# Expert output stage: in-place residual update in the gathered rows, a three-slot intermediate, and re-based semaphore waits

A Trainium2 kernel in raw Bass, reviewed for correctness before it was run.

## The reference

~~~python
import numpy as np
import jax
import jax.numpy as jnp
def _softmax(x, axis=-1):
    return jax.nn.softmax(x, axis=axis)
def _gelu(x):
    return jax.nn.gelu(x, approximate=True)
def _silu(x):
    return jax.nn.silu(x)
def _sigmoid(x):
    return jax.nn.sigmoid(x)
def _layernorm(x, axis=-1, eps=1e-05):
    m = jnp.mean(x, axis=axis, keepdims=True)
    v = jnp.var(x, axis=axis, keepdims=True)
    return (x - m) / jnp.sqrt(v + eps)
def _scatter_add(tgt, idx, src, axis=0):
    return tgt.at[idx].add(src)
def _segment_sum(src, seg, n):
    return jax.ops.segment_sum(src, seg, n)
kernel_name = 'mk_xattn_ffn_d1_seqx_r4_d99a1c'
def setup_inputs(seed: int=0):
    np.random.seed(seed)
    _w = jnp.asarray
    def _rec_inputs():
        import jax
        import jax.numpy as jnp
        _rk = jax.random.key(seed)
        x = -0.0005207 + 1.001 * jax.random.normal(jax.random.fold_in(_rk, 1), (2, 1024, 256), jnp.float32)
        _lenS = 1024 - jax.random.randint(jax.random.fold_in(_rk, 7), (2,), 0, max(1, 1024 // 4) + 1, jnp.int32)
        _lenS2 = 154 - jax.random.randint(jax.random.fold_in(_rk, 8), (2,), 0, max(1, 154 // 4) + 1, jnp.int32)
        _ctx_1024P = jax.random.normal(jax.random.fold_in(_rk, 11), (2, 16, 256), jnp.float32)
        _ctx_1024c = jax.random.dirichlet(jax.random.fold_in(_rk, 511), 0.3 * jnp.ones((16,), jnp.float32), (2, 154))
        _ctx_1024t = jnp.einsum('bsk,bkd->bsd', _ctx_1024c, _ctx_1024P)
        _ctx_1024t = _ctx_1024t * jax.lax.rsqrt(jnp.mean(jnp.square(_ctx_1024t)) + 1e-12) * 0.953939
        ctx_1024 = 4.13588e-05 + 0.999923 * (_ctx_1024t + 0.3 * jax.random.normal(jax.random.fold_in(_rk, 611), (2, 154, 256), jnp.float32))
        _validS = jnp.arange(1024)[None, :] < _lenS[:, None]
        _validS2 = jnp.arange(154)[None, :] < _lenS2[:, None]
        _causal = jnp.tril(jnp.ones((1024, 1024), dtype=bool))
        mask_BxSxS2_bk0 = jnp.logical_not(jnp.broadcast_to(_validS2[:, None, :], (2, 1024, 154)))
        return (x, ctx_1024, mask_BxSxS2_bk0)
    x, ctx_1024, mask_BxSxS2_bk0 = _rec_inputs()
    def _L0_xattn_setup():
        import jax, jax.numpy as jnp
        import numpy as np
        NUM_HEADS = 16
        def softmax1(attn):
            padded = jnp.pad(attn, ((0, 0), (0, 0), (0, 0), (0, 1)))
            return jax.nn.softmax(padded, axis=-1)[..., :-1]
        key = jax.random.key(seed)
        ks = jax.random.split(key, 7)
        B, N, M, C = (2, 256, 1024, 256)
        x = jax.random.normal(ks[0], (B, N, C), dtype=jnp.float32)
        context = jax.random.normal(ks[1], (B, M, C), dtype=jnp.float32)
        mask = jax.random.randint(ks[2], (B, N, M), 0, 2) > 0
        s = 1.0 / np.sqrt(C)
        Wq = jax.random.normal(ks[3], (C, C), dtype=jnp.float32) * s
        Wkv = jax.random.normal(ks[4], (C, 2 * C), dtype=jnp.float32) * s
        Wproj = jax.random.normal(ks[5], (C, C), dtype=jnp.float32) * s
        bproj = jnp.zeros((C,), dtype=jnp.float32)
        return {'x': x, 'context': context, 'mask': mask, 'Wq': Wq, 'Wkv': Wkv, 'Wproj': Wproj, 'bproj': bproj}
    _L0_xattn_all = _L0_xattn_setup()
    _L0_xattn_in = {k: v for k, v in _L0_xattn_all.items() if k in ('Wq', 'Wkv', 'Wproj', 'bproj')}
    del _L0_xattn_all
    def _L0_ffn_setup():
        import math
        import jax, jax.numpy as jnp
        import numpy as np
        NUM_EXPERTS = 8
        CAPACITY_FACTOR = 1.5
        key = jax.random.key(seed)
        ks = jax.random.split(key, 4)
        B, T, D, F, E = (4, 512, 256, 1024, NUM_EXPERTS)
        scale = 0.02
        return {'x': jax.random.normal(ks[0], (B, T, D), dtype=jnp.float32), 'router_w': jax.random.normal(ks[1], (E, D), dtype=jnp.float32) * scale, 'w1': jax.random.normal(ks[2], (E, D, F), dtype=jnp.float32) * scale, 'b1': jnp.zeros((E, F), dtype=jnp.float32), 'w2': jax.random.normal(ks[3], (E, F, D), dtype=jnp.float32) * scale, 'b2': jnp.zeros((E, D), dtype=jnp.float32)}
    _L0_ffn_all = _L0_ffn_setup()
    _L0_ffn_in = {k: v for k, v in _L0_ffn_all.items() if k in ('router_w', 'w1', 'b1', 'w2', 'b2')}
    del _L0_ffn_all
    return {'x': x, 'ctx_1024': ctx_1024, 'mask_BxSxS2_bk0': mask_BxSxS2_bk0, 'L0_xattn_Wq': _L0_xattn_in['Wq'], 'L0_xattn_Wkv': _L0_xattn_in['Wkv'], 'L0_xattn_Wproj': _L0_xattn_in['Wproj'], 'L0_xattn_bproj': _L0_xattn_in['bproj'], 'L0_ffn_router_w': _L0_ffn_in['router_w'], 'L0_ffn_w1': _L0_ffn_in['w1'], 'L0_ffn_b1': _L0_ffn_in['b1'], 'L0_ffn_w2': _L0_ffn_in['w2'], 'L0_ffn_b2': _L0_ffn_in['b2']}
def reference(x, ctx_1024, mask_BxSxS2_bk0, L0_xattn_Wq, L0_xattn_Wkv, L0_xattn_Wproj, L0_xattn_bproj, L0_ffn_router_w, L0_ffn_w1, L0_ffn_b1, L0_ffn_w2, L0_ffn_b2):
    import jax
    import jax.numpy as jnp
    def _L0_xattn_ref(x, context, mask, Wq, Wkv, Wproj, bproj):
        import jax, jax.numpy as jnp
        import numpy as np
        NUM_HEADS = 16
        def softmax1(attn):
            padded = jnp.pad(attn, ((0, 0), (0, 0), (0, 0), (0, 1)))
            return jax.nn.softmax(padded, axis=-1)[..., :-1]
        B, N, C = x.shape
        M = context.shape[1]
        H = NUM_HEADS
        d = C // H
        scale = d ** (-0.5)
        q = (x @ Wq).reshape(B, N, H, d).transpose(0, 2, 1, 3)
        kv = (context @ Wkv).reshape(B, M, 2, H, d)
        k = kv[:, :, 0].transpose(0, 2, 1, 3)
        v = kv[:, :, 1].transpose(0, 2, 1, 3)
        attn = jnp.einsum('bhnd,bhmd->bhnm', q, k) * scale
        neg = -jnp.finfo(attn.dtype).max
        attn = jnp.where(mask[:, None, :, :], neg, attn)
        attn = softmax1(attn)
        out = jnp.einsum('bhnm,bhmd->bhnd', attn, v)
        out = out.transpose(0, 2, 1, 3).reshape(B, N, C)
        return out @ Wproj + bproj
    def _L0_ffn_ref(x, router_w, w1, b1, w2, b2):
        import math
        import jax, jax.numpy as jnp
        import numpy as np
        NUM_EXPERTS = 8
        CAPACITY_FACTOR = 1.5
        B, T, D = x.shape
        E = router_w.shape[0]
        N = B * T
        C = max(math.ceil(CAPACITY_FACTOR * N / E), 1)
        x_flat = x.reshape(N, D)
        logits = x_flat @ router_w.T
        probs = jax.nn.softmax(logits, axis=-1)
        chosen_e = jnp.argmax(probs, axis=-1)
        chosen_p = jnp.max(probs, axis=-1)
        onehot = jax.nn.one_hot(chosen_e, E, dtype=jnp.float32)
        pos = jnp.take_along_axis(jnp.cumsum(onehot, axis=0), chosen_e[:, None], axis=1)[:, 0] - 1.0
        pos = pos.astype(jnp.int32)
        kept = pos < C
        pos_c = jnp.clip(pos, 0, C - 1)
        buf = jnp.zeros((E, C, D), dtype=x.dtype).at[chosen_e, pos_c].add(x_flat * kept[:, None].astype(x.dtype))
        h = jax.nn.gelu(jnp.einsum('ecd,edf->ecf', buf, w1) + b1[:, None, :], approximate=False)
        eo = jnp.einsum('ecf,efd->ecd', h, w2) + b2[:, None, :]
        y = eo[chosen_e, pos_c] * (chosen_p * kept.astype(x.dtype))[:, None]
        return y.reshape(B, T, D)
    x = x + _L0_xattn_ref(_layernorm(x, axis=-1), ctx_1024, mask_BxSxS2_bk0, L0_xattn_Wq, L0_xattn_Wkv, L0_xattn_Wproj, L0_xattn_bproj)
    x = x + _L0_ffn_ref(_layernorm(x, axis=-1), L0_ffn_router_w, L0_ffn_w1, L0_ffn_b1, L0_ffn_w2, L0_ffn_b2)
    return x
_drawn_inputs = setup_inputs
def setup_inputs(seed=0):
    import zlib
    import numpy as np
    out = dict(_drawn_inputs(seed))
    spreads = {'L0_xattn_bproj': (0.0, 0.1), 'L0_ffn_b1': (0.0, 0.8), 'L0_ffn_b2': (0.0, 0.46)}
    factors = {'L0_ffn_w1': 3.005, 'L0_ffn_w2': 2.817}
    for name, (base, spread) in spreads.items():
        noise = np.random.default_rng([zlib.crc32(name.encode()), seed]).standard_normal(out[name].shape)
        drawn = base * np.exp(spread * noise) if base else spread * noise
        out[name] = jnp.asarray(drawn.astype(out[name].dtype))
    for name, factor in factors.items():
        out[name] = (out[name] * factor).astype(out[name].dtype)
    return out
~~~

## The kernel before

This version passed the check below.

Parts that the change does not touch are left out, as marked.

~~~python
from contextlib import ExitStack
import concourse.bass as bass
from concourse import mybir
F32 = mybir.dt.float32
F32R = mybir.dt.float32r
BF16 = mybir.dt.bfloat16
I32 = mybir.dt.int32
U8 = mybir.dt.uint8
ALU = mybir.AluOpType
ACT = mybir.ActivationFunctionType
AX_X = mybir.AxisListType.X
P = 128
NEG = -1.0e30
EPS = 1e-5
HEADS = 16
STAGES = [
    ("proj", 0), ("keys", 0), ("mask", 0), ("scan", 0), ("proj", 1), ("mask", 1), ("small", 0),
    ("mix", 0), ("keys", 1), ("proj", 2), ("mask", 2), ("fold", 0),
    ("mix", 1), ("proj", 3), ("mask", 3), ("fold", 1),
    ("mix", 2), ("fold", 2), ("mix", 3), ("fold", 3), ("route", 3), ("assign", 0),
]
ROUTE_AT = 8
# ... lines 23 to 57 left out
def build(nc, x, ctx, mask, wq, wkv, wproj, bproj, router, w1, b1, w2, b2, out):
    B, N, D = x.shape
    M = ctx.shape[1]
    H = HEADS
    DH = D // H
    E, _, F = w1.shape
    KC = D // P
    HH = H // KC
    G = H // 2
    CH = 512
    NCH = B * N // CH
    PER_B = N // CH
    TT = CH // P
    T = B * N // P
    MR = M - P
    RP = 32
    MP = P + RP
    UN = 10
    AU = 5
    CAP = max(-(-3 * B * N // (2 * E)), 1)
    JT = CAP // P
    J = E * JT
    FC = F // P
    ROW = D + 4
    NTOK = B * N
    SCALE = float(DH) ** -0.5
    assert D == 256 and NCH == 4 and 0 < MR < RP and CAP % P == 0 and E % 2 == 0 and H * DH == D
    FAR = float(2 * NTOK)
# ... lines 86 to 89 left out
    rows = nc.dram_tensor("rows", [NTOK, ROW], F32, kind="Internal").ap()
# ... lines 91 to 93 left out
    with ExitStack() as stack:
        def make(scope):
            def sb(name, shape, dt=F32):
                return scope.enter_context(nc.sbuf_tensor(name, shape, dt))
            return sb
        sb = make(stack)
        def sem(name):
            return stack.enter_context(nc.semaphore(name))
        bank = [stack.enter_context(nc.psum_tensor(f"bank{i}", [P, 512], F32)) for i in range(8)]
        a_bank, st_bank, o_bank, z_bank, small_bank = bank[0:2], bank[2:4], bank[4], bank[5], bank[6:8]
        t_bank, y_bank, h_bank = bank[0:2], bank[2:4], bank[4:8]
        ident = sb("ident", [P, P])
        xr = sb("xr", [P, T, ROW])
        b1T = sb("b1T", [P, E * FC])
        tok = sb("tok", [P, J])
        tokfar = sb("tokfar", [P, J])
        tok_store = sb("tok_store", [P, J], I32)
        tok_load = sb("tok_load", [P, J], I32)
        w1_sb = [sb("w1_sb0", [P, KC, F])]
        w2_sb = [sb("w2_sb0", [P, FC, D])]
        attention = ExitStack()
        sa = make(attention)
# ... lines 116 to 123 left out
        rT = sa("rT", [P, KC, E])
        b1_sb = sa("b1_sb", [E * FC, P])
        headsel = sa("headsel", [P, HH])
        pairsel = sa("pairsel", [P, 2, P])
# ... lines 128 to 158 left out
        mx = sa("mx", [P, TT, H])
        mxr = sa("mxr", [P, TT, H])
        mxx = sa("mxx", [P, TT, H])
        nmT = sa("nmT", [H, CH], F32R)
        pt = sa("pt", [P, UN, CH])
        rz = sa("rz", [P, CH])
        att = sa("att", [P, KC, CH])
        xn2 = sa("xn2", [P, 2, D])
        xn2T = sa("xn2T", [P, TT, KC, P])
        lg = sa("lg", [P, TT, E])
        lmax = sa("lmax", [P, TT])
        below = sa("below", [P, TT, E])
        lex = sa("lex", [P, TT, E])
        lsum = sa("lsum", [P, TT])
        rank = sa("rank", [P, TT, E])
        best = sa("best", [P, TT])
        onehot = sa("onehot", [P, T, E], BF16)
        cum = sa("cum", [P, T, E])
        ebs = sa("ebs", [P, T, E])
        pos = sa("pos", [P, T])
        jslot = sa("jslot", [P, T])
        over = sa("over", [P, T, JT])
        pslot = sa("pslot", [P, T])
        spare = negm[:, :, :].rearrange("p t m -> p (t m)")
        psel = spare[:, 0:T * P].rearrange("p (t m) -> p t m", t=T)
        what = spare[:, T * P:T * (P + 3 * J)].rearrange("p (t c j) -> p t c j", t=T, c=3)
        jsel = spare[:, T * (P + 3 * J):T * (P + 4 * J)].rearrange("p (t j) -> p t j", t=T)
        slots = sa("slots", [P, 3, J])
        attention.close()
        w1_sb.append(sb("w1_sb1", [P, KC, F]))
        w2_sb.append(sb("w2_sb1", [P, FC, D]))
        xg = sb("xg", [P, J, ROW])
        b2_sb = sb("b2_sb", [P, E, D])
        gn = sb("gn", [P, 2, JT, D])
        gT = sb("gT", [P, 2, KC, CAP])
        hT = sb("hT", [P, FC, CAP])
        y1 = sb("y1", [P, D])
        y2 = sb("y2", [P, JT, D])
        l_x = [sem(f"l_x{c}") for c in range(NCH)]
        l_ctx, l_wq, l_mask, l_small = sem("l_ctx"), sem("l_wq"), sem("l_mask"), sem("l_small")
        l_ks = [sem(f"l_ks{b}") for b in range(B)]
        l_qs = [sem(f"l_qs{i}") for i in range(2)]
        l_max = [sem(f"l_max{i}") for i in range(2)]
        l_rows, l_out, l_b2 = sem("l_rows"), sem("l_out"), sem("l_b2")
        l_w = [sem(f"l_w{s}") for s in range(2)]
        l_gather = [sem(f"l_gather{s}") for s in range(2)]
        l_store = [sem(f"l_store{j}") for j in range(JT)]
        pool_step, dve_step = sem("pool_step"), sem("dve_step")
        consts_made, mask_made, xn_made, rstd_made, xb_made, kdlo_made = (
            sem("consts_made"), sem("mask_made"), sem("xn_made"), sem("rstd_made"), sem("xb_made"), sem("kdlo_made"))
        small_full, small_act, small_dve = sem("small_full"), sem("small_act"), sem("small_dve")
        scan_full, scan_read = sem("scan_full"), sem("scan_read")
        st_full, exp_done, pv_done, att_made = sem("st_full"), sem("exp_done"), sem("pv_done"), sem("att_made")
        stats_made, qhi_made, qlo_made, khi_made, kdhi_made, klo_made = (
            sem("stats_made"), sem("qhi_made"), sem("qlo_made"), sem("khi_made"), sem("kdhi_made"), sem("klo_made"))
        v_made, sel_made, max_made, x1_made, xn2_made = sem("v_made"), sem("sel_made"), sem("max_made"), sem("x1_made"), sem("xn2_made")
        below_made, lex_made, gate_made, onehot_made, what_made, tok_made = (
            sem("below_made"), sem("lex_made"), sem("gate_made"), sem("onehot_made"), sem("what_made"), sem("tok_made"))
        gn_made, t_full, gT_made = sem("gn_made"), sem("t_full"), sem("gT_made")
        h_full, h_made, y_full, y_read, y_made = sem("h_full"), sem("h_made"), sem("y_full"), sem("y_read"), sem("y_made")
        def unit_of(u):
            return (u // 4, u % 4) if u < 8 else (None, u - 8)
        def pv_batch_of(u):
            return min(u // 4, 2)
        def act_count(name):
            return sum(who == "act" for _, who in jobs[:job_at[name] + 1])
        def dve_count(name):
            return sum(who == "dve" for _, who in jobs[:job_at[name] + 1])
        def small(name):
            return small_bank[job_at[name] % 2]
        block = stack.enter_context(nc.Block())
        @block.sync
        def _(sp):
            def load_x(c):
                sp.dma_start(xr[:, c * TT:(c + 1) * TT, 0:D], x_t[:, c * TT:(c + 1) * TT, :]).then_inc(l_x[c], 16)
            def keys(b):
                for half in range(KC):
                    sp.wait_ge(kdhi_made, b * KC + half + 1)
                    sp.wait_ge(kdlo_made, b * KC + half + 1)
                    if b == 0 and half == 0:
                        sp.wait_ge(consts_made, 1)
                    for gg in range(G // KC):
# ... lines 241 to 248 left out
            def proj(c):
                sp.wait_ge(qlo_made, KC * (c + 1))
                if c >= 2:
                    sp.wait_ge(st_full, 2 * UN * (c - 1))
                else:
                    sp.wait_ge(consts_made, 1)
                for g in range(G):
# ... lines 256 to 259 left out
            def maxima(c):
                sp.wait_ge(small_act, act_count(("max", c)))
                if c >= 2:
                    sp.wait_ge(st_full, 2 * UN * (c - 1))
# ... lines 264 to 271 left out
            def load_expert(e, s):
                e_ = bass.ds(e, 1) if not isinstance(e, int) else slice(e, e + 1)
                sp.dma_start(w1_sb[s][:, :, :], w1[e_].rearrange("e (k p) f -> p (e k) f", p=P)).then_inc(l_w[s], 16)
                sp.dma_start(w2_sb[s][:, :, :], w2[e_].rearrange("e (k p) d -> p (e k) d", p=P)).then_inc(l_w[s], 16)
# ... lines 276 to 311 left out
        def _(pool):
# ... lines 313 to 370 left out
            def make_mask(c):
                sl = slice(c * TT, (c + 1) * TT)
                if c == 0:
                    pool.wait_ge(l_mask, 16)
                p.tensor_scalar(negm[:, sl, 0:P], mask_sb[:, sl, 0:P], NEG, None, ALU.mult)
                for i in range(4):
                    ins = p.tensor_scalar(negm[:, sl, P + RP * i:P + RP * i + MR], mask_sb[:, sl, P:M], NEG, None, ALU.mult)
                ins.then_inc(mask_made, 1)
            def proj(c):
                pool.wait_ge(stats_made, c + 1)
                steps.up(p.tensor_scalar(var[:, :], mv[:, :, 1], EPS, None, ALU.add))
                steps.settle()
                steps.up(p.tensor_tensor(rstd[:, :], var[:, :], neghalf[:, :], ALU.pow))
                steps.settle()
                if c:
                    pool.wait_ge(small_full, job_at[("xT", c - 1, KC - 1)] + 1)
                for t in range(TT):
                    ins = p.tensor_scalar(xn[:, t, :], xr[:, c * TT + t, 0:D], mv[:, t, 0:1], rstd[:, t:t + 1],
# ... lines 389 to 392 left out
                if c == 1:
                    make_mask(1)
                    make_mask(2)
                    make_mask(3)
                    pool.wait_ge(l_small, 64)
                for cc in {0: [], 1: [0, 1], 2: [2], 3: [3]}[c]:
                    pool.wait_ge(xn_made, cc + 1)
                    for t in range(cc * TT, (cc + 1) * TT):
                        ins = p.tensor_tensor(xr[:, t, 0:D], xr[:, t, 0:D], bp_sb[:, :], ALU.add)
                    ins.then_inc(xb_made, 1)
            def keys(b):
                for half in range(KC):
                    pool.wait_ge(klo_made, b * KC + half + 1)
                    if b:
                        pool.wait_ge(l_ks[b - 1], 16 * 6 * G)
                    ins = p.tensor_tensor(kd_lo[:, half], k_lo[:, half, :].bitcast(F32).unsqueeze(1).to_broadcast([P, HH, MP]),
                                          headsel[:, :].unsqueeze(2).to_broadcast([P, HH, MP]), ALU.mult)
                    ins.then_inc(kdlo_made, 1)
            def fold(c):
                sl = slice(c * TT, (c + 1) * TT)
                pool.wait_ge(x1_made, c + 1)
                steps.up(p.tensor_scalar(var2[:, :], xr[:, sl, D + 1], EPS, None, ALU.add))
                steps.settle()
                p.tensor_tensor(xr[:, sl, D + 1], var2[:, :], neghalf[:, :], ALU.pow).then_inc(rstd_made, 1)
            make_consts()
            for stage, c in STAGES:
                if stage == "proj":
                    proj(c)
                if stage == "keys":
                    keys(c)
                if stage == "scan":
                    make_late_consts()
                if stage == "fold":
                    fold(c)
            pool.wait_ge(tok_made, 1)
            pool.wait_ge(l_rows, 16 * NCH)
            def gather(e):
                if e >= 2:
                    pool.wait_ge(l_gather[e % 2], 16 * JT * (e // 2))
                for j in range(JT * e, JT * (e + 1)):
                    p.indirect_dma_start(xg[:, j, :], None, rows, bass.IndirectOffsetOnAxis(ap=tok_load[:, j:j + 1], axis=0),
                                         bounds_check=NTOK - 1, oob_is_err=False).then_inc(l_gather[e % 2], 16)
            gather(0)
            gather(1)
            pool.wait_ge(l_out, 16 * NCH)
            for e in range(E):
                if e + 2 < E:
                    gather(e + 2)
                for j in range(JT):
                    pool.wait_ge(y_made, JT * e + j + 1)
                    p.indirect_dma_start(out_rows, bass.IndirectOffsetOnAxis(ap=tok_store[:, JT * e + j:JT * e + j + 1], axis=0),
                                         y2[:, j, :], None, bounds_check=NTOK - 1, oob_is_err=False).then_inc(l_store[j], 16)
            for j in range(JT):
                pool.wait_ge(l_store[j], 16 * E)
        @block.tensor
        def _(pe):
            mm, tr = nc.tensor.matmul, nc.tensor.transpose
            def open_small(name):
                n = job_at[name]
                if n >= 2:
                    before = jobs[n - 2][0]
                    if jobs[n - 2][1] == "act":
                        pe.wait_ge(small_act, act_count(before))
                    else:
                        pe.wait_ge(small_dve, dve_count(before))
                return small(name)
            def proj(c):
                pe.wait_ge(xn_made, c + 1)
                if c == 0:
                    pe.wait_ge(consts_made, 1)
                for k in range(KC):
                    ps = open_small(("xT", c, k))
                    for t in range(TT):
                        ins = tr(ps[:, t * P:(t + 1) * P], xn[:, t, k * P:(k + 1) * P], ident[:, :])
                    ins.then_inc(small_full, 1)
                if c == 0:
                    pe.wait_ge(l_wq, 16)
                pe.wait_ge(small_act, act_count(("xT", c, KC - 1)))
                for half in range(KC):
                    ps = open_small(("q", c, half))
                    for k in range(KC):
                        ins = mm(ps[:, :], wq_sb[:, k, half * P:(half + 1) * P], xT[:, k, :], start=(k == 0), stop=(k == KC - 1))
                    ins.then_inc(small_full, 1)
            def keys(b):
                if b == 0:
                    pe.wait_ge(l_ctx, 48)
                ps = open_small(("ctxT", b))
                for k in range(KC):
# ... lines 481 to 504 left out
            def scan(c, i):
# ... lines 506 to 515 left out
                if u < 4:
                    half, h4 = divmod(u, 2)
                    m_ = negm[:, c * TT + t, 0:P].unsqueeze(1).to_broadcast([P, 4, P])
                    mm(ps[:, :], identb[:, :], m_, start=True, stop=False)
                    ins = mm(ps[:, :], q_hi[:, half, tok_], kd_hi[:, half, 4 * h4:4 * h4 + 4, 0:P], start=False, stop=True)
                else:
                    m_ = negm[:, c * TT + t, P:MP].unsqueeze(1).to_broadcast([P, H, RP])
                    mm(ps[:, :], identb[:, :], m_, start=True, stop=False)
                    for half in range(KC):
                        ins = mm(ps[:, half * HH * RP:(half + 1) * HH * RP], q_hi[:, half, tok_],
                                 kd_hi[:, half, :, P:MP], start=False, stop=(half == KC - 1))
                ins.then_inc(scan_full, 1)
            def maxima(c):
                pe.wait_ge(max_made, c + 1)
                ps = open_small(("max", c))
                for t in range(TT):
                    ins = tr(ps[0:H, t * P:(t + 1) * P], mxx[:, t, :], ident[:, :])
# ... lines 533 to 613 left out
            def turn_small():
# ... lines 615 to 619 left out
                ps = open_small(("b1T",))
                tr(ps[:, 0:E * FC], b1_sb[:, :], ident[0:E * FC, 0:E * FC]).then_inc(small_full, 1)
            def assign():
                pe.wait_ge(onehot_made, NCH)
# ... lines 624 to 657 left out
            def turn(e, s):
                for j in range(JT):
# ... lines 660 to 663 left out
                    for k in range(KC):
                        ins = tr(ps[:, k * P:(k + 1) * P], gn[:, s, j, k * P:(k + 1) * P], ident[:, :])
                    ins.then_inc(t_full, 1)
            def expert(it, s, last):
                e = it * 2 + s
                pe.wait_ge(l_w[s], it * 32 + 32)
                pe.wait_ge(gT_made, e * JT + (JT + 2))
                for f in range(FC):
                    pe.wait_ge(h_made, e * FC + (f + 1))
                    ps = h_bank[f % 4]
                    for k in range(KC):
                        ins = mm(ps[:, 0:CAP], w1_sb[s][:, k, f * P:(f + 1) * P], gT[:, s, k, :], start=(k == 0), stop=(k == KC - 1))
                    ins.then_inc(h_full, 1)
                if not last:
                    turn(e + 1, 1 - s)
                for j in range(JT):
                    if j == 0:
                        pe.wait_ge(h_made, e * FC + (FC + 4))
                    pe.wait_ge(y_read, e * JT + (j + 1))
                    ps = y_bank[(JT * s + j) % 2]
                    for f in range(FC):
                        ins = mm(ps[:, 0:D], hT[:, f, j * P:(j + 1) * P], w2_sb[s][:, f, :], start=(f == 0), stop=(f == FC - 1))
                    ins.then_inc(y_full, 1)
            turn(0, 0)
            with pe.Fori(0, E // 2 - 1) as it:
                expert(it, 0, False)
                expert(it, 1, False)
            expert(E // 2 - 1, 0, False)
            expert(E // 2 - 1, 1, True)
        @block.scalar
        def _(act):
            a = nc.scalar
            def full(name):
                act.wait_ge(small_full, job_at[name] + 1)
                return small(name)
            def proj(c):
                if c:
                    act.wait_ge(small_full, job_at[("q", c - 1, KC - 1)] + 1)
                for k in range(KC):
                    ps = full(("xT", c, k))
                    a.activation(xT[:, k, :], ps[:, :], ACT.Copy).then_inc(small_act, 1)
                for half in range(KC):
                    ps = full(("q", c, half))
                    if c and half == 0:
                        act.wait_ge(scan_full, TT * AU * c)
                        act.wait_ge(l_qs[(c - 1) % 2], 16 * 3 * G * ((c - 1) // 2 + 1))
                        act.wait_ge(qlo_made, KC * c)
                    a.activation(q_hi[:, half, :], ps[:, :], ACT.Copy).then_inc(qhi_made, 1)
            def keys(b):
                ps = full(("ctxT", b))
                if b:
                    act.wait_ge(small_full, job_at[("vr", b - 1)] + 1)
                a.activation(ctxT[:, :, 0:M], ps[:, 0:KC * MP].rearrange("p (k m) -> p k m", k=KC)[:, :, 0:M],
                             ACT.Copy).then_inc(small_act, 1)
                for half in range(KC):
                    ps = full(("k", b, half))
                    if b:
                        act.wait_ge(kdhi_made, KC * b)
                        act.wait_ge(klo_made, KC * b)
                    a.activation(k_hi[:, half, :], ps[:, 0:MP], ACT.Copy).then_inc(khi_made, 1)
            def turn_mask(c):
                ps = full(("maskT", c))
                if c >= 2:
                    act.wait_ge(st_full, 2 * UN * (c - 1))
                a.activation(maskT[c % 2][:, :, :].rearrange("p r n -> p (r n)"), ps[:, :].bitcast(BF16), ACT.Copy).then_inc(small_act, 1)
            def maxima(c):
                ps = full(("max", c))
                if c:
                    act.wait_ge(l_max[(c - 1) % 2], 16 * G * ((c - 1) // 2 + 1))
                a.activation(nmT[:, :], ps[0:H, :], ACT.Copy, scale=-1.0).then_inc(small_act, 1)
            def exponentials(c, i):
                n = 2 * UN * c + i
                hf, u = divmod(n, UN)
                act.wait_ge(st_full, n + 1)
                if hf:
                    act.wait_ge(pv_done, 3 * (hf - 1) + pv_batch_of(u) + 1)
                a.activation(pt[:, n % UN, :], st_bank[n % 2][:, :], ACT.Exp, scale=SCALE).then_inc(exp_done, 1)
            def route(c):
                for t in range(TT):
                    ps = full(("nT", c, t))
                    if c and t == 0:
                        act.wait_ge(small_full, job_at[("logits", c - 1)] + 1)
                    a.activation(xn2T[:, t, :, :].rearrange("p k n -> p (k n)"), ps[:, 0:D], ACT.Copy).then_inc(small_act, 1)
                act.wait_ge(below_made, c + 1)
                a.activation(lex[:, :, :], below[:, :, :], ACT.Exp).then_inc(lex_made, 1)
            for stage, c in STAGES:
                if stage == "proj":
                    proj(c)
                if stage == "keys":
                    keys(c)
                if stage == "mask":
                    turn_mask(c)
                if stage == "scan":
                    maxima(c)
                if stage == "small":
                    ps = full(("rT",))
                    a.activation(rT[:, :, :].rearrange("p k e -> p (k e)"), ps[:, 0:KC * E], ACT.Copy).then_inc(small_act, 1)
                    ps = full(("b1T",))
                    a.activation(b1T[:, :], ps[:, 0:E * FC], ACT.Copy).then_inc(small_act, 1)
                if stage == "mix":
                    for i in range(2 * UN):
                        exponentials(c, i)
                        if c and i == ROUTE_AT:
                            route(c - 1)
                    if c < NCH - 1:
                        maxima(c + 1)
                if stage == "route":
                    route(c)
            def turned(e, s):
                for j in range(JT):
                    act.wait_ge(t_full, JT * e + j + 1)
                    if j == 0:
                        act.wait_ge(h_full, (e - 1) * FC if not isinstance(e, int) else max(e - 1, 0) * FC)
                    a.activation(gT[:, s, :, j * P:(j + 1) * P], t_bank[(JT * s + j) % 2][:, 0:D].rearrange("p (k n) -> p k n", k=KC),
                                 ACT.Copy).then_inc(gT_made, 1)
            def expert(it, s, last):
                e = it * 2 + s
                for f in range(FC):
                    act.wait_ge(h_full, e * FC + (f + 1))
                    a.activation(hT[:, f, :], h_bank[f % 4][:, 0:CAP], ACT.Gelu, bias=b1T[:, bass.ds(e * FC + f, 1)]
                                 if not isinstance(e, int) else b1T[:, e * FC + f:e * FC + f + 1]).then_inc(h_made, 1)
                if not last:
                    turned(e + 1, 1 - s)
            act.sem_inc(h_made, 4)
            act.sem_inc(gT_made, 2)
            turned(0, 0)
            with act.Fori(0, E // 2 - 1) as it:
                expert(it, 0, False)
                expert(it, 1, False)
            expert(E // 2 - 1, 0, False)
            expert(E // 2 - 1, 1, True)
        @block.vector
        def _(dve):
            steps = Count(dve, dve_step)
            v = nc.vector
            def full(name):
                dve.wait_ge(small_full, job_at[name] + 1)
                return small(name)
            def proj(c):
                dve.wait_ge(l_x[c], 16)
                if c:
                    dve.wait_ge(xn_made, c)
                for t in range(TT):
                    steps.up(v.bn_stats(stats[:, t, :], xr[:, c * TT + t, 0:D]))
                steps.settle()
                for t in range(TT):
                    ins = v.bn_aggr(mv[:, t, :], stats[:, t, :])
                ins.then_inc(stats_made, 1)
                for half in range(KC):
                    ps = full(("q", c, half))
                    dve.wait_ge(qhi_made, KC * c + half + 1)
                    if c and half == 0:
                        dve.wait_ge(l_qs[(c - 1) % 2], 16 * 3 * G * ((c - 1) // 2 + 1))
                    v.tensor_tensor(q_lo[:, half, :], ps[:, :], q_hi[:, half, :].bitcast(F32), ALU.subtract).then_inc(qlo_made, 1)
                    dve.wait_ge(qlo_made, KC * c + half + 1)
                    dve.engine_nop().then_inc(small_dve, 1)
            def keys(b):
                for half in range(KC):
# ... lines 822 to 828 left out
                    if b:
                        dve.wait_ge(scan_full, TT * AU * PER_B * b)
                        dve.wait_ge(l_ks[b - 1], 16 * 6 * G)
                    else:
                        dve.wait_ge(consts_made, 1)
                    v.tensor_tensor(kd_hi[:, half], k_hi[:, half, :].bitcast(F32).unsqueeze(1).to_broadcast([P, HH, MP]),
# ... lines 835 to 857 left out
            def scan(c, i):
                t, u = divmod(i, AU)
                n = c * TT * AU + i
                dve.wait_ge(scan_full, n + 1)
                if i == 0 and c:
                    dve.wait_ge(max_made, c)
                if u < 4:
                    v.tensor_reduce(mx[:, t, 4 * u:4 * u + 4], a_bank[n % 2][:, :].rearrange("p (h m) -> p h m", h=4),
                                    AX_X, ALU.max).then_inc(scan_read, 1)
                else:
                    v.tensor_reduce(mxr[:, t, :], a_bank[n % 2][:, :].rearrange("p (h m) -> p h m", h=H),
                                    AX_X, ALU.max).then_inc(scan_read, 1)
            def maxima(c):
                dve.wait_ge(scan_read, TT * AU * (c + 1))
                if c:
                    dve.wait_ge(small_full, job_at[("max", c - 1)] + 1)
                v.tensor_tensor(mxx[:, :, :], mx[:, :, :], mxr[:, :, :], ALU.max).then_inc(max_made, 1)
            def divide(c, half):
                hf = 2 * c + half
# ... lines 877 to 884 left out
            def fold(c):
                dve.wait_ge(xb_made, c + 1)
                for t in range(TT):
                    ps = full(("fold", c, t))
                    tt = c * TT + t
                    v.tensor_tensor(xr[:, tt, 0:D], ps[:, 0:D], xr[:, tt, 0:D], ALU.add).then_inc(small_dve, 1)
                dve.wait_ge(small_dve, dve_count(("fold", c, TT - 1)))
                dve.wait_ge(stats_made, min(NCH, c + 3))
# ... lines 893 to 898 left out
            def route(c):
# ... lines 900 to 923 left out
                steps.settle()
                steps.up(v.tensor_reduce(best[:, :], rank[:, :, :], AX_X, ALU.max))
                steps.settle()
                v.tensor_tensor(onehot[:, sl, :], rank[:, :, :], best[:, :].unsqueeze(2).to_broadcast([P, TT, E]),
                                ALU.is_equal).then_inc(onehot_made, 1)
                dve.wait_ge(lex_made, c + 1)
                steps.up(v.tensor_reduce(lsum[:, :], lex[:, :, :], AX_X, ALU.add))
                steps.settle()
                v.reciprocal(xr[:, sl, D + 2], lsum[:, :]).then_inc(gate_made, 1)
            def assign():
# ... lines 934 to 939 left out
                steps.settle()
                steps.up(v.tensor_reduce(pos[:, :], cum[:, :, :], AX_X, ALU.add))
                steps.up(v.tensor_reduce(jslot[:, :], ebs[:, :, :], AX_X, ALU.add))
                steps.settle()
                for m in range(1, JT + 1):
                    steps.up(v.tensor_scalar(over[:, :, m - 1], pos[:, :], float(m * P), None, ALU.is_ge))
                steps.settle()
                for m in range(1, JT + 1):
                    steps.up(v.tensor_tensor(jslot[:, :], jslot[:, :], over[:, :, m - 1], ALU.add))
                    steps.up(v.scalar_tensor_tensor(out=pos[:, :], in0=over[:, :, m - 1], scalar=-float(P) if m < JT else float(NTOK),
                                                    in1=pos[:, :], op0=ALU.mult, op1=ALU.add))
                    steps.settle()
                steps.up(v.tensor_tensor(psel[:, :, :], lane[:, :].unsqueeze(1).to_broadcast([P, T, P]),
# ... lines 953 to 955 left out
                steps.settle()
                steps.up(v.tensor_scalar(what[:, :, 0, :], jsel[:, :, :], part[:, 0:1], None, ALU.mult))
                steps.up(v.tensor_tensor(what[:, :, 1, :], jsel[:, :, :], tileno[:, :, :], ALU.mult))
                steps.up(v.tensor_copy(what[:, :, 2, :], jsel[:, :, :]))
# ... lines 960 to 964 left out
                steps.up(v.scalar_tensor_tensor(out=tok[:, :], in0=slots[:, 1, :], scalar=float(P), in1=slots[:, 0, :],
                                                op0=ALU.mult, op1=ALU.add))
                steps.settle()
                steps.up(v.scalar_tensor_tensor(out=tokfar[:, :], in0=slots[:, 2, :], scalar=-FAR, in1=tok[:, :],
                                                op0=ALU.mult, op1=ALU.add))
                steps.settle()
                steps.up(v.tensor_scalar(tok_store[:, :], tokfar[:, :], FAR, None, ALU.add))
                steps.up(v.tensor_scalar(tok_load[:, :], tokfar[:, :], FAR, float(NTOK - 1), ALU.add, ALU.min))
                steps.settle()
                dve.engine_nop().then_inc(tok_made, 1)
            for stage, c in STAGES:
                if stage == "proj":
                    proj(c)
                if stage == "keys":
                    keys(c)
                    if c:
                        selectors(c)
                if stage == "scan":
                    for i in range(TT * AU):
                        scan(c, i)
                    maxima(c)
                    selectors(0)
                if stage == "mix":
                    for i in range(2 * UN):
                        if c < NCH - 1:
                            scan(c + 1, i)
                        if c and i == ROUTE_AT:
                            route(c - 1)
                        if i == 11:
                            divide(c, 0)
                    if c < NCH - 1:
                        maxima(c + 1)
                    divide(c, 1)
                if stage == "fold":
                    fold(c)
                if stage == "route":
                    route(c)
                if stage == "assign":
                    assign()
            def at(t, e, j):
                return t[:, bass.ds(e * JT + j, 1), :] if not isinstance(e, int) else t[:, e * JT + j:e * JT + j + 1, :]
            def normalise(e, s, uses):
                for j in range(JT):
                    if j == 0:
                        dve.wait_ge(l_gather[s], uses * (16 * JT))
                        if not (isinstance(e, int) and e == 0):
                            dve.wait_ge(t_full, (e - 1) * JT)
                    r = at(xg, e, j)
                    ins = v.tensor_scalar(gn[:, s, j, :], r[:, 0, 0:D], r[:, 0, D:D + 1], r[:, 0, D + 1:D + 2],
                                          ALU.subtract, ALU.mult)
                ins.then_inc(gn_made, 1)
            def expert(it, s, last):
                e = it * 2 + s
                if not last:
                    normalise(e + 1, 1 - s, it + (1 + s))
                for j in range(JT):
                    dve.wait_ge(y_full, e * JT + (j + 1))
                    dve.wait_ge(y_made, e * JT + j)
                    b2_e = b2_sb[:, bass.ds(e, 1), :] if not isinstance(e, int) else b2_sb[:, e:e + 1, :]
                    v.tensor_tensor(y1[:, :], y_bank[(JT * s + j) % 2][:, 0:D], b2_e[:, 0, :], ALU.add).then_inc(y_read, 1)
                    dve.wait_ge(y_read, e * JT + (j + 3))
                    dve.wait_ge(l_store[j], e * 16)
                    r = at(xg, e, j)
                    v.scalar_tensor_tensor(out=y2[:, j, :], in0=y1[:, :], scalar=r[:, 0, D + 2:D + 3], in1=r[:, 0, 0:D],
                                           op0=ALU.mult, op1=ALU.add).then_inc(y_made, 1)
            dve.sem_inc(y_read, 2)
            normalise(0, 0, 1)
            dve.wait_ge(l_b2, 16)
            with dve.Fori(0, E // 2 - 1) as it:
                expert(it, 0, False)
                expert(it, 1, False)
            expert(E // 2 - 1, 0, False)
            expert(E // 2 - 1, 1, True)
_INS = ['x', 'ctx_1024', 'mask_BxSxS2_bk0', 'L0_xattn_Wq', 'L0_xattn_Wkv', 'L0_xattn_Wproj', 'L0_xattn_bproj',
        'L0_ffn_router_w', 'L0_ffn_w1', 'L0_ffn_b1', 'L0_ffn_w2', 'L0_ffn_b2']
_OUTS = [((2, 1024, 256), 'float32')]
def kernel(**inputs):
    import numpy as _np
    import concourse.bacc as _bacc
    from concourse import mybir as _mybir
    from concourse.bass_utils import run_bass_kernel_spmd as _run
    nc = _bacc.Bacc("TRN2", target_bir_lowering=False, num_devices=1)
    arrays, args = {}, []
    for name in _INS:
        a = _np.ascontiguousarray(inputs[name])
        arrays[f"in_{name}_dram"] = a
        args.append(nc.dram_tensor(f"in_{name}_dram", a.shape, _mybir.dt.from_np(a.dtype), kind="ExternalInput").ap())
    for i, (shape, dtype) in enumerate(_OUTS):
        dt = _mybir.dt.from_np(_np.dtype(dtype))
        args.append(nc.dram_tensor(f"out_{i}_dram", shape, dt, kind="ExternalOutput").ap())
    build(nc, *args)
    r = _run(nc, [arrays], core_ids=[0])
    return r.results[0]["out_0_dram"]
~~~

## The change

The change drops the staging buffer `y2`. The gated expert output plus residual is written back over columns 0:D of the gathered row in `xg`, and the scatter DMA reads it from there. `y1` becomes one slot per capacity tile, so the bias add of one tile need not wait for the gated add of the tile just before it. `y_made` starts with a credit of JT to express that three-slot ring, and the vector engine no longer waits for scatter completions. The guards in `turned` and `normalise` are restated as "everything up to the preceding expert is done".

~~~diff
--- before.py
+++ after.py
@@ -191,10 +191,9 @@
         b2_sb = sb("b2_sb", [P, E, D])
         gn = sb("gn", [P, 2, JT, D])
         gT = sb("gT", [P, 2, KC, CAP])
         hT = sb("hT", [P, FC, CAP])
-        y1 = sb("y1", [P, D])
-        y2 = sb("y2", [P, JT, D])
+        y1 = sb("y1", [P, JT, D])
         l_x = [sem(f"l_x{c}") for c in range(NCH)]
         l_ctx, l_wq, l_mask, l_small = sem("l_ctx"), sem("l_wq"), sem("l_mask"), sem("l_small")
         l_ks = [sem(f"l_ks{b}") for b in range(B)]
         l_qs = [sem(f"l_qs{i}") for i in range(2)]
@@ -438,11 +437,11 @@
             for e in range(E):
                 if e + 2 < E:
                     gather(e + 2)
                 for j in range(JT):
-                    pool.wait_ge(y_made, JT * e + j + 1)
+                    pool.wait_ge(y_made, JT * (e + 1) + j + 1)
                     p.indirect_dma_start(out_rows, bass.IndirectOffsetOnAxis(ap=tok_store[:, JT * e + j:JT * e + j + 1], axis=0),
-                                         y2[:, j, :], None, bounds_check=NTOK - 1, oob_is_err=False).then_inc(l_store[j], 16)
+                                         xg[:, JT * e + j, 0:D], None, bounds_check=NTOK - 1, oob_is_err=False).then_inc(l_store[j], 16)
             for j in range(JT):
                 pool.wait_ge(l_store[j], 16 * E)
         @block.tensor
         def _(pe):
@@ -771,10 +770,10 @@
                     route(c)
             def turned(e, s):
                 for j in range(JT):
                     act.wait_ge(t_full, JT * e + j + 1)
-                    if j == 0:
-                        act.wait_ge(h_full, (e - 1) * FC if not isinstance(e, int) else max(e - 1, 0) * FC)
+                    if j == 0 and not (isinstance(e, int) and e == 0):
+                        act.wait_ge(h_full, e * FC)
                     a.activation(gT[:, s, :, j * P:(j + 1) * P], t_bank[(JT * s + j) % 2][:, 0:D].rearrange("p (k n) -> p k n", k=KC),
                                  ACT.Copy).then_inc(gT_made, 1)
             def expert(it, s, last):
                 e = it * 2 + s
@@ -1007,9 +1006,9 @@
                 for j in range(JT):
                     if j == 0:
                         dve.wait_ge(l_gather[s], uses * (16 * JT))
                         if not (isinstance(e, int) and e == 0):
-                            dve.wait_ge(t_full, (e - 1) * JT)
+                            dve.wait_ge(t_full, e * JT)
                     r = at(xg, e, j)
                     ins = v.tensor_scalar(gn[:, s, j, :], r[:, 0, 0:D], r[:, 0, D:D + 1], r[:, 0, D + 1:D + 2],
                                           ALU.subtract, ALU.mult)
                 ins.then_inc(gn_made, 1)
@@ -1018,17 +1017,17 @@
                 if not last:
                     normalise(e + 1, 1 - s, it + (1 + s))
                 for j in range(JT):
                     dve.wait_ge(y_full, e * JT + (j + 1))
-                    dve.wait_ge(y_made, e * JT + j)
+                    dve.wait_ge(y_made, e * JT + (j + 1))
                     b2_e = b2_sb[:, bass.ds(e, 1), :] if not isinstance(e, int) else b2_sb[:, e:e + 1, :]
-                    v.tensor_tensor(y1[:, :], y_bank[(JT * s + j) % 2][:, 0:D], b2_e[:, 0, :], ALU.add).then_inc(y_read, 1)
+                    v.tensor_tensor(y1[:, j, :], y_bank[(JT * s + j) % 2][:, 0:D], b2_e[:, 0, :], ALU.add).then_inc(y_read, 1)
                     dve.wait_ge(y_read, e * JT + (j + 3))
-                    dve.wait_ge(l_store[j], e * 16)
                     r = at(xg, e, j)
-                    v.scalar_tensor_tensor(out=y2[:, j, :], in0=y1[:, :], scalar=r[:, 0, D + 2:D + 3], in1=r[:, 0, 0:D],
+                    v.scalar_tensor_tensor(out=r[:, 0, 0:D], in0=y1[:, j, :], scalar=r[:, 0, D + 2:D + 3], in1=r[:, 0, 0:D],
                                            op0=ALU.mult, op1=ALU.add).then_inc(y_made, 1)
             dve.sem_inc(y_read, 2)
+            dve.sem_inc(y_made, JT)
             normalise(0, 0, 1)
             dve.wait_ge(l_b2, 16)
             with dve.Fori(0, E // 2 - 1) as it:
                 expert(it, 0, False)
~~~

## The check

The check is the build for the chip, then a run in the instruction-level simulator with its race detector on. The run must end, and the outputs must be finite and agree with the reference within bounds. The ways it can end:

A. it passes
B. a data race: two accesses to the same memory (SBUF, PSUM or DRAM) that nothing orders, a PSUM bank conflict among them
C. a semaphore race: a wait that different increments can meet, or an increment or clear that is not ordered with a wait and can change what the wait sees
D. deadlock or hang: instructions wait on each other for ever, whether the build finds the cycle, the simulator stops, or the run times out
E. NaN or inf turns up in an output or on the way
F. wrong values: finite, but they differ from the reference by more than the check allows
G. a read of memory that was never written or still holds another tile's data, or an access out of bounds
H. the build refuses the kernel: no space, an operand or instruction that the hardware rules do not allow, or a check of the builder such as low-precision accumulation
I. the chip stops the program with an error

## The review, before the run

Constants: E=8, CAP=384, JT=3, J=24, FC=8, KC=2, D=256, ROW=260.

**`y1` ring, write after read.** `tensor_tensor` of (e, j) overwrites `y1[:, j, :]`, last read by the `scalar_tensor_tensor` of (e-1, j). That reader is real increment 3(e-1)+j+1 = 3e+j-2 of `y_made`. With `dve.sem_inc(y_made, JT)` it brings the count to 3e+j+1, exactly the value in `dve.wait_ge(y_made, e * JT + (j + 1))`. For e=0 the credit alone meets 1, 2 and 3, and nothing has been read yet.

**`y1`, read after write.** `dve.wait_ge(y_read, e * JT + (j + 3))` with the credit of 2 requires 3e+j+1 real increments, so it covers this tile's own bias add. This line is unchanged.

**In-place write to `xg`.** J=24 slots serve 24 (e, j) pairs, so no slot is gathered into twice. Three earlier accesses matter:
- The gather DMA is complete, because `normalise(e)` waited on `l_gather[s]` earlier in the same stream.
- The read in `normalise(e)` is finished. It leads through `gn_made`, `t_full`, `gT_made` and the matmuls to `y_full`, which the vector engine waits on before this tile.
- The instruction's own read of `r[:, 0, 0:D]` has the same pattern as its output, as in the in-place adds of `fold` and `assign`. The gate at column D+2 is outside the written range.

**Scatter from `xg`.** Pool waits for `JT * (e + 1) + j + 1` = 3 + (3e+j+1), the credit plus this tile's increment. No later write touches that slot, so removing `dve.wait_ge(l_store[j], e * 16)` loses no needed order. The source is `xg[:, JT * e + j, 0:D]`, 256 contiguous elements per partition, the same shape as before.

**DRAM output.** More scatters can be in flight together. Each kept token has one slot, and empty slots carry an out-of-range index (FAR=4096 against a bound of 2047), so no row is written twice. Scatters of different `j` of one expert were already unordered in the passing version.

**`l_store`.** The only wait left is the final one for 16*8=128, the full total. No intermediate wait can be met by a mixture of increments.

**`turned`.** The call for e+1 now waits for `h_full` of (e+1)*8. The scalar engine already waited for that value in the last Gelu of expert e, so the wait is stronger than the two-slot `gT` needs and adds no cycle. For expert 0 the wait is skipped; the old one was for zero.

**`normalise`.** The call for e+1 waits for `t_full` of 3(e+1), meaning `turn(e)` is done. At e=0 that is `turn(0, 0)`, which needs only `normalise(0)` and the scalar engine. For later e, PE runs `turn(e)` before the outputs of e-1, which the vector engine has already consumed. No deadlock arises, and `gn` reuse is covered with margin.

**PSUM.** Output n uses y bank n%2, and PE waits for n+1 on `y_read` with a credit of 2, so the read of n-2 is covered. This is unchanged.

**Space and aliasing.** `y1` at 3 KiB per partition replaces 4 KiB of `y1` plus `y2`, at the same place after `attention.close()`. Its first write still follows `y_full`.

**Build rules.** The output now has a register-held offset inside `Fori`. The instruction has three dynamic operands (scalar, in1, out), and `normalise` already has three. The PSUM page of the Trainium skill mentions outputs at register-held offsets, so the form exists. The operands are all fp32 and start at partition 0.

**Numerics.** The same two operations run in the same order on the same values.

**Least trusted place.** The `y_made` credit deserves the least trust: any unshown waiter would be released one expert early. Both shown waiters, Pool and vector, were adjusted. Weight reuse in the sync stream depends on PE reads, for which `y_full` and `h_full` are the natural signals. The dynamic output offset comes next.

Chances: A 89%, B 4%, C 1%, D 1%, E 0.5%, F 1.5%, G 0.5%, H 2%, I 0.5%.

Forecast: A

## The result

The version passed the check.

## Which parts matter

Each of these was run through the same check:

- the change without its part at lines 775 to 776 (from `if j == 0:`) of the kernel before: passed the check

## Why

**What the runs decide.** The changed version passed. The same change with the old wait kept in `turned` also passed. The stronger form, `act.wait_ge(h_full, e * FC)`, is therefore not what makes the version hold. Every other slip named below is not run.

**The `y_made` credit.** `dve.sem_inc(y_made, JT)` adds 3 before any real increment.
- Real increments number 24, so the semaphore ends at 27.
- Pool's last wait is `JT * (e + 1) + j + 1` with e=7 and j=2, which is also 27.
- For any (e, j), that wait needs 3e+j+1 real increments, the last of which is that tile's own gated add.

If Pool's old value `JT * e + j + 1` had stayed, the credit would have released each scatter one expert too early. It would then have read `xg` with nothing ordering it after the in-place write.

**Reuse of `y1[:, j, :]`.** The slot's last reader is the gated add of (e-1, j), which is real increment 3e+j-2. The credit makes that 3e+j+1, exactly `dve.wait_ge(y_made, e * JT + (j + 1))`.
- The old value `e * JT + j` with the credit would have stopped one increment short, at tile (e-1, j-1), or the last tile of expert e-2 when j=0.
- With the raised vector wait but no credit, the vector engine would stop at its first tile. The waiter is the wait for 1 before the bias add. The only increment comes from `scalar_tensor_tensor` further down the same stream, so the engine would wait for itself.

**The gated add reading `y1`.** `dve.wait_ge(y_read, e * JT + (j + 3))`, with its credit of 2, needs 3e+j+1 bias adds. That includes the one just issued on the same engine.

**Writing into `xg` in place.** The earlier accesses to a slot are its gather and the read in `normalise`.
- The gather is ordered by `dve.wait_ge(l_gather[s], uses * (16 * JT))`.
- The `normalise` read precedes `gn_made`. The chain runs on through the transposes, `gT_made` and the matmuls to `y_full`, on which the vector engine waits before the write. For experts 0 to 6 the raised wait `t_full` of `e * JT` in the next `normalise` gives a shorter chain.
- PE's wait on `gn_made` is in lines not printed, and the pass is consistent with it.

The add reads and writes the same elements, and the scalar columns D to D+2 lie outside 0:D.

**Dropping the wait on `l_store[j]`.** That wait protected `y2[:, j, :]`, which each expert reused. `xg` is `[P, J, ROW]` with J=24, one slot per (e, j), so nothing rewrites a slot after its scatter. With a ring of two experts in `xg`, `gather(e + 2)`, which Pool issues before the scatters of expert e, would write rows still in use, and an order of its own would be needed.

**Output rows.** Same-`j` scatters of successive experts are now unordered as well. Their writes are disjoint because each kept token holds one slot and empty slots get an index past `bounds_check=NTOK - 1`.

**What is not settled.** No run left out the raised `normalise` wait, so whether the old `t_full` value would also pass is unknown. It is also not shown that the change saves time.

## On a chip

The pass does not show that the scatters behave the same on a chip if two of them ever name one output row. The DMA page of the Trainium skill says that nothing orders DMAs across the 16 engines short of a wait on a completion semaphore, and that a repeated destination index within one DMA keeps one writer's data, so the result rests on the slot assignment in the code giving distinct rows. No chip run is shown, so timing on a chip is also open.

## The review in hindsight

The forecast was right. The deciding step was to write the credit and the tile's own increment as one sum, "3 + (3e+j+1)", for Pool. The same arithmetic was applied to the `y1` ring, where the needed count came out equal to the wait. The second decisive step was counting 24 slots against 24 (e, j) pairs, which closes the removal of the `l_store[j]` wait.

The remark that the new wait in `turned` "is stronger than the two-slot `gT` needs" is consistent with the run that kept the old wait and passed. The caution about unshown `y_made` waiters was fair and did not materialise. No real flaw stands out.

## What to carry to other kernels

When a semaphore gains an initial credit, recompute every wait on it, on every engine, as credit plus real increments, and check that the largest wait does not exceed the final total. When a staging buffer and its completion wait are removed together, count the slots of the buffer that takes over against all of its uses; if any slot is written again, look for another order between that write and the DMA's read. A raised wait in a change is not necessarily a needed one: here the version with the old wait in `turned` passed as well.
